# A change to a kernel

A Trainium2 kernel in raw Bass. Each change is traced through the code before it is run; then its result is given, and at the end why.

## The inputs

From the reference program:

~~~python
kernel_name = 'mk_decoder_postln_d1_seqx_r8_f940e2'
~~~

The reference program's inputs, by name, type and shape:

~~~text
x: float32 [16, 128, 256]
fside_S2_0: float32 [128]
ctx_2048: float32 [16, 128, 256]
L0_attn_wq: float32 [256, 256]
L0_attn_wk: float32 [256, 256]
L0_attn_wv: float32 [256, 256]
L0_attn_wo: float32 [256, 256]
L0_attn_fq1_w: float32 [16, 16]
L0_attn_fq1_b: float32 [16]
L0_attn_fq2_w: float32 [16, 16]
L0_attn_fq2_b: float32 [16]
L0_attn_fk1_w: float32 [16, 16]
L0_attn_fk1_b: float32 [16]
L0_attn_fk2_w: float32 [16, 16]
L0_attn_fk2_b: float32 [16]
L0_attn_norm_w: float32 [16]
L0_xattn_k: float32 [16, 256]
L0_ffn_gate_W_packed: int32 [2048, 128]
L0_ffn_gate_scales: float32 [2048, 8]
L0_ffn_up_W_packed: int32 [2048, 128]
L0_ffn_up_scales: float32 [2048, 8]
L0_ffn_down_W_packed: int32 [256, 1024]
L0_ffn_down_scales: float32 [256, 64]
~~~

## The kernel

This version passes the check below. Parts that the changes do not touch are left out, as marked.

~~~python
import concourse.bass as bass
from concourse import mybir
from contextlib import ExitStack
F32 = mybir.dt.float32
F32R = mybir.dt.float32r
I32 = mybir.dt.int32
ALU = mybir.AluOpType
ACT = mybir.ActivationFunctionType
AX = mybir.AxisListType
P = 128
B, S, D = 16, 128, 256
H, DK = 16, 16
NB = 4
G = B // NB
T = NB * S
KT = D // P
HT = 8
CH, CI = 16, 8
F = 2048
NT = F // P
QC = 256
NQ = F // QC
LN_EPS = 1e-5
RMS_EPS = 1e-5
def count(eng, sem, per_group, g, k):
    value = per_group * g + k
    if isinstance(value, int) and value <= 0:
        return
    eng.wait_ge(sem, value)
def decoder_layer(nc, x, xT, ctx, ctxT, wq, wk, wvT, woT, fT, bias, skip, toep,
                  gate_p, gate_s, up_p, up_s, down_p, down_s, out):
    x_v = x.rearrange("b t f -> t b f")
    out_v = out.rearrange("b t f -> t b f")
# ... lines 34 to 36 left out
    with ExitStack() as stack:
        def sb(name, shape, dt=F32):
            return stack.enter_context(nc.sbuf_tensor(name, shape, dt))
        def sem(name):
            return stack.enter_context(nc.semaphore(name))
# ... lines 42 to 44 left out
        ffn_hi = sb("ffn_hi", [P, 3, 2, F], F32R)
        ffn_lo = sb("ffn_lo", [P, 3, 2, F], F32R)
        toep_sb = sb("toep_sb", [P, CH, 2 * P])
        ident = sb("ident", [P, P])
        causal = sb("causal", [P, P])
        head_one = sb("head_one", [P, HT, DK])
        skip_mat = sb("skip_mat", [P, CH, CI])
        head_sel = sb("head_sel", [P, HT])
# ... lines 53 to 57 left out
        xT_sb = sb("xT_sb", [P, KT, T])
        x1T_sb = sb("x1T_sb", [P, KT, T])
        conv_sb = sb("conv_sb", [P, KT, NB, S])
        x_sb = sb("x_sb", [P, NB, D])
# ... lines 62 to 64 left out
        qT_sb = sb("qT_sb", [P, KT, T])
# ... lines 66 to 70 left out
        ctx_sb = sb("ctx_sb", [P, NB, D])
# ... lines 72 to 75 left out
        x2_sb = sb("x2_sb", [P, NB, D])
        qbd = sb("qbd", [P, 4, T])
        kv_sb = qbd[:, 0:2, :]
        z_sb = qbd[:, 2:4, :]
        psum = [stack.enter_context(nc.psum_tensor(f"bank{i}", [P, T], F32)) for i in range(8)]
# ... lines 81 to 86 stand in the diff
            "ld_fold", "ld_wo", "ld_toep", "ld_small", "ld_xT", "ld_x", "ld_ctxT", "ld_ctx", "stored")
        ld_w = sems("ld_w_even", "ld_w_odd")
        fold_mm, proj_mm, v_mm, s_mm, o_mm, ms_mm, rT_mm, wo_mm, x1T_mm = sems(
            "fold_mm", "proj_mm", "v_mm", "s_mm", "o_mm", "ms_mm", "rT_mm", "wo_mm", "x1T_mm")
        y_mm, cT_mm, skip_mm, x2T_mm, gate_mm, up_mm, down_mm = sems(
            "y_mm", "cT_mm", "skip_mm", "x2T_mm", "gate_mm", "up_mm", "down_mm")
        fold_ready, q2_ready, v_ready, sq_ready, wide_ready, rT_ready, x1T_ready = sems(
            "fold_ready", "q2_ready", "v_ready", "sq_ready", "wide_ready", "rT_ready", "x1T_ready")
        x2hi_ready, gelu_ready, ihi_ready, relu_ready, whi_ready = sems(
# ... lines 96 to 111 stand in the diff
                return early.enter_context(nc.sbuf_tensor(name, shape, dt))
            raw_w = sbe("raw_w", [P, 2, QC], I32)
            raw_s = sbe("raw_s", [P, 2, QC])
            code = sbe("code", [P, 2, QC], I32)
            sign = sbe("sign", [P, QC], I32)
            sgn_scale = sbe("sgn_scale", [P, 2, QC])
            relu4 = sbe("relu4", [P, 2, QC])
            relu6 = sbe("relu6", [P, 2, QC])
            weight = sbe("weight", [P, 2, QC])
        x2T_hi = sb("x2T_hi", [P, 2, T], F32R)
        x2T_lo = sb("x2T_lo", [P, 2, T], F32R)
        inter = sb("inter", [P, T])
        inter_hi = sb("inter_hi", [P, 2, T], F32R)
        inter_lo = sb("inter_lo", [P, 2, T], F32R)
# ... lines 126 to 130 left out
        def channels(tile, kt, h):
            return tile[:, kt, :].rearrange("p (b c) -> p b c", c=S)[:, :, h * CI:(h + 1) * CI]
        def pairs(tile, i):
            return tile[:, i, :].rearrange("p (k b j i) -> p k b j i", k=KT, b=NB, i=CI)
        units = [(m, c) for m in range(3) for c in range(NQ)]
# ... lines 136 to 177 stand in the diff
        block = stack.enter_context(nc.Block())
        @block.sync
        def _(sp):
            def load(g):
                tok, seq = (g * T, g * NB) if isinstance(g, int) else (sp.snap(g * T), sp.snap(g * NB))
                count(sp, proj_mm, 8, g, 0)
                sp.dma_start(xT_sb[:], xT_v[:, :, bass.ds(tok, T)]).then_inc(ld_xT, 16)
                if isinstance(g, int):
                    sp.wait_ge(fold_mm, 4)
                count(sp, z_ready, 16, g, 0)
                sp.dma_start(ctxT_sb[:], ctxT_v[:, :, bass.ds(tok, T)]).then_inc(ld_ctxT, 16)
# ... lines 189 to 198 stand in the diff
            sp.dma_start(raw_wq, wq.rearrange("(k p) n -> p k n", p=P)).then_inc(ld_fold, 16)
            sp.dma_start(raw_wk, wk.rearrange("(k p) n -> p k n", p=P)).then_inc(ld_fold, 16)
# ... lines 201 to 222 stand in the diff
            nc.gpsimd.memset(skip_mat[:], 1.0).then_inc(filled, 1)
            nc.gpsimd.memset(minus_half[:], -0.5).then_inc(filled, 1)
            nc.gpsimd.memset(v_sb[:], 0.0).then_inc(filled, 1)
            nc.gpsimd.memset(act_bias[:, 0:1], -0.5).then_inc(filled, 1)
            nc.gpsimd.memset(act_bias[:, 1:2], -1.5).then_inc(filled, 1)
            pool.wait_ge(filled, 8)
            masks = ((head_one, HT, DK), (skip_mat, CH, CI))
            for tile, n, w in masks:
                nc.gpsimd.affine_select(out=tile[:], in_=tile[:], compare_op=ALU.is_ge, fill=0.0, base=0,
                                        pattern=[[-w, n], [0, w]], channel_multiplier=1).then_inc(pool_mask, 1)
            pool.wait_ge(pool_mask, 2)
            for tile, n, w in masks:
                nc.gpsimd.affine_select(out=tile[:], in_=tile[:], compare_op=ALU.is_ge, fill=0.0, base=w - 1,
                                        pattern=[[w, n], [0, w]], channel_multiplier=-1).then_inc(const_ready, 1)
            nc.gpsimd.affine_select(out=ident[:], in_=ident[:], compare_op=ALU.not_equal, fill=1.0,
                                    base=0, pattern=[[-1, P]], channel_multiplier=1).then_inc(const_ready, 1)
            nc.gpsimd.affine_select(out=causal[:], in_=causal[:], compare_op=ALU.is_ge, fill=0.0,
                                    base=0, pattern=[[1, P]], channel_multiplier=-1).then_inc(const_ready, 1)
            def unpack(step):
                n = step - 1
                if n < 0 or n >= NU:
# ... lines 244 to 246 left out
                nc.gpsimd.tensor_tensor(relu6[:, n % 2], relu4[:, n % 2], relu6[:, n % 2], ALU.subtract)\
                    .then_inc(sum6_ready, 1)
                pool.wait_ge(sum6_ready, n + 1)
                pool.wait_ge(scale_ready, n + 1)
                if n >= 2:
                    pool.wait_ge(whi_ready, n - 1)
# ... lines 253 to 260 stand in the diff
                                        ALU.pow).then_inc(rms_ready, 1)
            def rstd(g, ln):
                count(pool, ve_ready[ln], 2, g, 2)
                nc.gpsimd.tensor_tensor(ve[:, ln, :], ve[:, ln, :], minus_half[:].broadcast_to([P, NB]),
                                        ALU.pow).then_inc(rstd_ready[ln], 1)
            def outproj(g, j):
                if j == 1:
                    rstd(g, 0)
            def x1T(g, _):
# ... lines 270 to 272 left out
                nc.gpsimd.tensor_tensor(prod_sb[:].rearrange("p k t -> p (k t)"),
                                        x_sb[:].rearrange("p b f -> p (b f)"),
                                        ctx_sb[:].rearrange("p b f -> p (b f)"), ALU.mult).then_inc(prod_ready, 1)
            def conv(g, h):
                if h == 0:
                    count(pool, ld_ctxT, 16, g, 16)
                    count(pool, x1T_ready, 2, g, 2)
                    count(pool, s_mm, 16, g, 16)
                if h >= 2:
                    count(pool, y_mm, 16, g, h - 1)
                for kt in range(KT):
# ... lines 284 to 300 stand in the diff
                act.wait_ge(fold_mm, i + 1)
                nc.scalar.activation(fold_w[:, i].rearrange("p k n -> p (k n)"), fb[i][:, :], ACT.Copy)\
                    .then_inc(fold_ready, 1)
            act.wait_ge(filled, 8)
            act.wait_ge(bd_ready, 1)
            def unpack(n):
                if n < NU:
                    act.wait_ge(code_ready, n + 1)
                    if n >= 2:
                        act.wait_ge(sum6_ready, n - 1)
                    nc.scalar.activation(relu4[:, n % 2], code[:, n % 2], ACT.Relu, bias=act_bias[:, 0:1],
                                         scale=0.125)\
                        .then_inc(relu_ready, 1)
                    if n >= 2:
# ... lines 315 to 324 stand in the diff
                    return
                is_q = p % 4 == 0
                count(act, proj_mm, 8, g, p + 1)
                count(act, qk_ready, 4, g, p // 2 - 1)
                if p < 4:
                    count(act, wo_mm, 2, g, 0)
                nc.scalar.activation(gate_q[:, (p // 2) % 2, :], fb[0][:, :], ACT.Identity,
                                     scale=DK ** -0.5 if is_q else 1.0,
                                     bias=b_small[:, 5:6] if is_q else b_small[:, 3:4]).then_inc(q2_ready, 1)
            def vproj(g, j):
                count(act, v_mm, 2, g, j + 1)
                count(act, o_mm, 16, g, 0)
# ... lines 337 to 352 stand in the diff
            def x1T(g, _):
# ... lines 354 to 366 stand in the diff
                    count(act, ilo_ready, NT, g, n)
                nc.scalar.activation(inter[:], gate_ps[:, :], ACT.Gelu_apprx_tanh).then_inc(gelu_ready, 1)
                count(act, inter_ready, NT, g, n + 1)
# ... lines 370 to 376 stand in the diff
            dve.wait_ge(const_ready, 4)
            for i in range(4):
                nc.vector.tensor_tensor(f_bd[:, i, :].rearrange("p (h e) -> p h e", e=DK), head_one[:],
                                        f_small[:, i, :].unsqueeze(1).broadcast_to([P, HT, DK]), ALU.mult)\
                    .then_inc(dve_const, 1)
            nc.vector.tensor_copy(head_sel[:], head_one[:, :, 0]).then_inc(dve_const, 1)
            nc.vector.tensor_scalar(skip_mat[:], skip_mat[:], skip_sb[:, 0:1], None, ALU.mult).then_inc(dve_const, 1)
            nc.vector.tensor_scalar(b_small[:, 5:6], b_small[:, 1:2], DK ** -0.5, None, ALU.mult).then_inc(bd_ready, 1)
            dve.wait_ge(ld_wo, 32)
            nc.vector.tensor_scalar(wo_sb[:], wo_sb[:], b_small[:, 4:5], None, ALU.mult).then_inc(dve_const, 1)
            dve.wait_ge(dve_const, 7)
            def unpack(n):
                if n < NU:
                    u, w = n // 2, n % 2
                    dve.wait_ge(ld_w[u % 2], 32 * (u // 2 + 1))
                    if n >= 2:
                        dve.wait_ge(relu_ready, 2 * n - 2)
                        dve.wait_ge(deq_ready, n - 1)
                    nc.vector.tensor_scalar(code[:, n % 2], raw_w[:, u % 2], 4 * w, 7, ALU.logical_shift_right,
                                            ALU.bitwise_and).then_inc(code_ready, 1)
                    if n:
                        dve.wait_ge(scale_ready, n)
                    nc.vector.tensor_scalar(sign[:], raw_w[:, u % 2], 4 * w, 8, ALU.logical_shift_right,
                                            ALU.bitwise_and).then_inc(sign_ready, 1)
                    dve.wait_ge(sign_ready, n + 1)
                    nc.vector.scalar_tensor_tensor(sgn_scale[:, n % 2], sign[:], 4.0, raw_s[:, u % 2],
                                                   ALU.subtract, ALU.mult).then_inc(scale_ready, 1)
                if 1 <= n <= NU:
                    q = n - 1
# ... lines 406 to 413 stand in the diff
                                            ffn_hi[:, m, w, c * QC:(c + 1) * QC].bitcast(F32), ALU.subtract)\
                        .then_inc(wlo_ready, 1)
            def proj(g, p):
                if p % 2 == 0:
                    return
                mt, is_q = p // 4, p % 4 == 1
                count(dve, proj_mm, 8, g, p + 1)
                count(dve, q2_ready, 4, g, p // 2 + 1)
                if is_q:
                    count(dve, on_ready, 2, g, 0)
                else:
                    count(dve, skip_mm, 2, g, 0)
# ... lines 426 to 441 stand in the diff
                count(dve, s_mm, 16, g, u + 1)
                count(dve, o_mm, 16, g, u - 1)
                nc.vector.tensor_tensor(sc_sb[:, u % 2], fb[u % 2][:, :].rearrange("p (h c) -> p h c", c=P),
                                        causal[:].unsqueeze(1).broadcast_to([P, 4, P]), ALU.mult).then_inc(sm_ready, 1)
            def rms(g, _):
# ... lines 447 to 452 stand in the diff
                    nc.vector.tensor_tensor(o_sb[:, mt, :], fb[2 + mt][:, :], fac_sb[:, mt, :], ALU.mult)\
                        .then_inc(on_ready, 1)
            def stats(g, ln, tile, j):
                for b in (2 * j, 2 * j + 1):
                    if b == 0 and ln < 2:
                        count(dve, ln_ready[ln], NB, g, 0)
                    if b == 2:
                        count(dve, st_ready[ln], NB, g, 2)
                    nc.vector.bn_stats(st[:, ln, b, :], tile[:, b, :]).then_inc(st_ready[ln], 1)
                if j == 0:
                    return
                for b in (0, 1):
                    nc.vector.bn_aggr(mv[:, ln, b, :], st[:, ln, b, :]).then_inc(mv_ready[ln], 1)
                count(dve, st_ready[ln], NB, g, 4)
                count(dve, mv_ready[ln], NB, g, 2)
                nc.vector.tensor_scalar(ve[:, ln, 0:2], mv[:, ln, 0:2, 1], LN_EPS, None, ALU.add).then_inc(ve_ready[ln], 1)
                for b in (2, 3):
                    nc.vector.bn_aggr(mv[:, ln, b, :], st[:, ln, b, :]).then_inc(mv_ready[ln], 1)
            def normalise(g, ln, tile, into):
                count(dve, mv_ready[ln], NB, g, NB)
                nc.vector.tensor_scalar(ve[:, ln, 2:4], mv[:, ln, 2:4, 1], LN_EPS, None, ALU.add).then_inc(ve_ready[ln], 1)
                count(dve, rstd_ready[ln], 1, g, 1)
                for b in range(NB):
                    nc.vector.tensor_scalar(into[:, b, :], tile[:, b, :], mv[:, ln, b, 0:1], ve[:, ln, b:b + 1],
                                            ALU.subtract, ALU.mult).then_inc(ln_ready[ln], 1)
            def outproj(g, j):
                count(dve, wo_mm, 2, g, j + 1)
                count(dve, ld_x, 16, g, 16)
                both = x_sb[:, 2 * j:2 * j + 2].rearrange("p b f -> p (b f)")
                nc.vector.tensor_tensor(both, fb[j][:, :], both, ALU.add).then_inc(y_ready[0], 1)
# ... lines 483 to 486 left out
            def conv(g, h):
                count(dve, y_mm, 16, g, h + 1)
                count(dve, ld_ctxT, 16, g, 16)
                if h >= 2:
                    count(dve, conv_ready, 16, g, h - 1)
                for lt in range(KT):
                    c_i = channels(ctxT_sb, lt, h).unsqueeze(2).broadcast_to([P, NB, CI, CI])
                    last = nc.vector.tensor_tensor(pairs(z_sb, h % 2)[:, lt],
                                                   fb[h % 2][:, :].rearrange("p (k b j i) -> p k b j i", k=KT, b=NB, i=CI)[:, lt],
                                                   c_i, ALU.mult)
                last.then_inc(z_ready, 1)
# ... lines 498 to 527 stand in the diff
                    nc.vector.tensor_tensor(both, down_ps[j][:, :], both, ALU.add).then_inc(y_ready[2], 1)
# ... lines 529 to 536 stand in the diff
            pe.wait_ge(dve_const, 7)
            for i in range(4):
                raw = raw_wq if i < 2 else raw_wk
                for kt in range(KT):
                    for mt in range(KT):
                        at = kt * D + mt * P
                        last = nc.tensor.matmul(fb[i][:, at:at + P], raw[:, mt, kt * P:(kt + 1) * P], f_bd[:, i, :],
                                                start=True, stop=True)
                last.then_inc(fold_mm, 1)
            pe.wait_ge(ld_wo, 32)
            def proj(g, p):
# ... lines 548 to 554 stand in the diff
                    count(pe, qk_ready, 4, g, p // 2)
                else:
                    count(pe, q2_ready, 4, g, p // 2)
                w = fold_w[:, 2 * is_k + (0 if first else 1)]
                for kt in range(KT):
                    last = nc.tensor.matmul(fb[first][:, :], w[:, kt, mt * P:(mt + 1) * P], xT_sb[:, kt, :],
                                            start=kt == 0, stop=kt == KT - 1)
                last.then_inc(proj_mm, 1)
            def vproj(g, j):
                if j == 0:
                    count(pe, half_ready, 2, g, 0)
                for b in (2 * j, 2 * j + 1):
                    for kt in range(KT):
                        last = nc.tensor.matmul(fb[2 + j][:, (b % 2) * D:(b % 2 + 1) * D],
                                                xT_sb[:, kt, b * S:(b + 1) * S], wv_sb[:, kt, :],
                                                start=kt == 0, stop=kt == KT - 1)
                last.then_inc(v_mm, 1)
            def score(g, u):
                if u < 16:
                    mt, hc, b = u // 8, u // 4 % 2, u % 4
# ... lines 575 to 579 left out
                    nc.tensor.matmul(fb[u % 2][:, :].rearrange("p (h c) -> p h c", c=P),
                                     kT_sb[:, mt, b * S:(b + 1) * S], qbd[:, :, b * S:(b + 1) * S],
                                     start=True, stop=True).then_inc(s_mm, 1)
                if u >= 1:
                    u -= 1
                    mt, hc, b = u // 8, u // 4 % 2, u % 4
                    count(pe, v_ready, 2, g, 2)
                    count(pe, sm_ready, 16, g, u + 1)
                    for k in range(4):
                        pair, odd = (4 * hc + k) // 2, k % 2
                        last = nc.tensor.matmul(fb[2 + mt][32 * pair:32 * pair + 32, b * S:(b + 1) * S],
# ... lines 591 to 597 stand in the diff
                    at = b * H + mt * HT
# ... lines 599 to 605 stand in the diff
                    for b in range(NB):
                        at = b * D + mt * P
                        last = nc.tensor.transpose(fb[mt][:, b * S:(b + 1) * S], wide[:, at:at + P], ident[:])
                    last.then_inc(rT_mm, 1)
            def outproj(g, j):
                count(pe, on_ready, 2, g, 2)
                for b in (2 * j, 2 * j + 1):
                    for kt in range(KT):
                        last = nc.tensor.matmul(fb[j][:, (b % 2) * D:(b % 2 + 1) * D],
                                                o_sb[:, kt, b * S:(b + 1) * S], wo_sb[:, kt, :],
                                                start=kt == 0, stop=kt == KT - 1)
                last.then_inc(wo_mm, 1)
            def x1T(g, _):
                count(pe, x1_ready, NB, g, NB)
                for j in range(KT):
                    for b in range(NB):
                        last = nc.tensor.transpose(fb[2 + j][:, b * S:(b + 1) * S], x_sb[:, b, j * P:(j + 1) * P],
                                                   ident[:])
                    last.then_inc(x1T_mm, 1)
            def conv(g, h):
                if h == 0 and isinstance(g, int):
                    pe.wait_ge(ld_toep, 16)
                count(pe, kv_ready, 32, g, 2 * h + 2)
                if h >= 2:
                    count(pe, z_ready, 16, g, h - 1)
                n = NB * CI * CI
                diag, off = toep_sb[:, h, 0:P], toep_sb[:, h, P:2 * P]
                kv = kv_sb[:, h % 2, :]
# ... lines 634 to 644 stand in the diff
                    for b in (2 * j, 2 * j + 1):
                        for lt in range(KT):
# ... lines 647 to 657 stand in the diff
                return nc.tensor.matmul(ps, w_hi, x_hi, start=False, stop=stop, skip_group_check=True)
            def down(g, n):
                count(pe, ihi_ready, NT, g, n + 1)
                count(pe, ilo_ready, NT, g, n + 1)
                cols = slice(n // 2 * D, (n // 2 + 1) * D)
                for b in range(NB):
                    toks = slice(b * S, (b + 1) * S)
                    last = split_mm(down_ps[b // 2][:, (b % 2) * D:(b % 2 + 1) * D],
                                    inter_hi[:, n % 2, toks], inter_lo[:, n % 2, toks],
                                    ffn_hi[:, 2, n % 2, cols], ffn_lo[:, 2, n % 2, cols],
                                    n == 0 and b % 2 == 0, n == NT - 1)
                last.then_inc(down_mm, 1)
            def ffn(g, n):
                if n == 0:
                    count(pe, x2hi_ready, 2, g, 2)
                    count(pe, x2lo_ready, 2, g, 2)
                cols = slice(n * P, (n + 1) * P)
                for m, ps, free, done in ((0, gate_ps, gelu_ready, gate_mm), (1, up_ps, inter_ready, up_mm)):
                    if n:
                        count(pe, free, NT, g, n)
                    for w in range(2):
                        last = split_mm(ps[:, :], ffn_hi[:, m, w, cols], ffn_lo[:, m, w, cols],
                                        x2T_hi[:, w, :], x2T_lo[:, w, :], w == 0, w == 1)
                    last.then_inc(done, 1)
                if n >= 1:
# ... lines 683 to 690 stand in the diff
    from concourse.bass_utils import run_bass_kernel_spmd
    a = {name.removeprefix("L0_"): np.asarray(v) for name, v in inputs.items()}
    heads = HT
    taps = a["xattn_k"]
    padded = np.concatenate([np.zeros((CH, P - 1), taps.dtype), taps], axis=1)
    toep = padded[:, P - 1 + np.arange(2 * P)[None, :] - np.arange(P)[:, None]]
    def by_input(packed):
        t = packed.reshape(NT // 2, P, 2, -1).transpose(3, 0, 2, 1)
# ... lines 699 to 731 left out
~~~

## The check

Each version is built for the chip and then run in the instruction-level simulator with its race detector on. The run must end, and the outputs must be finite and agree with the reference within bounds. A version can fail by a data race, a semaphore race, a deadlock, NaN or inf, wrong values, a read of memory that it has not written, or a refusal by the build. The simulator fills memory that was never written with NaN and refuses most reads of bytes that still belong to an earlier tile. The race detector takes semaphore waits and drains, with what follows from them, as order. Queue order serves between TensorE's matmuls and transposes, except in the row-tile case below; on another engine it does not order a compute instruction's write after an earlier compute instruction's read, whatever the distance. It also counts as data races, when nothing orders them, two engines on one PSUM bank and 32-partition quadrant, reads included; two matmuls from different row tiles of one tiling mode into one bank and quadrant; and two Pool instructions in which different Q7 cores both read or both write the same 16 partitions, the cores being counted from each operand's start partition. A wait on an engine's compute instruction covers its earlier compute instructions. Most reads of SBUF or PSUM bytes last written under another tensor's name are refused, padding included.

## Change 1, to the kernel above

~~~diff
--- before.py
+++ after.py
@@ -81,6 +81,7 @@
         fb = psum[0:4]
         gate_ps, up_ps = psum[4], psum[5]
         down_ps = psum[6:8]
+        skip_ps = x2T_ps = psum[4:6]
         def sems(*names):
             return [sem(n) for n in names]
         ld_fold, ld_wo, ld_toep, ld_small, ld_xT, ld_x, ld_ctxT, ld_ctx, stored = sems(
@@ -96,16 +97,15 @@
             "x2hi_ready", "gelu_ready", "ihi_ready", "relu_ready", "whi_ready")
         dve_const, bd_ready, qk_ready, qbd_ready, sm_ready, on_ready, z_ready, conv_ready = sems(
             "dve_const", "bd_ready", "qk_ready", "qbd_ready", "sm_ready", "on_ready", "z_ready", "conv_ready")
-        ms_ready, half_ready, sk_ready, x2lo_ready, inter_ready = sems(
-            "ms_ready", "half_ready", "sk_ready", "x2lo_ready", "inter_ready")
+        ms_ready, half_ready, sk_ready, x2lo_ready, inter_ready, ilo_ready = sems(
+            "ms_ready", "half_ready", "sk_ready", "x2lo_ready", "inter_ready", "ilo_ready")
         code_ready, sign_ready, scale_ready, sum4_ready, wlo_ready = sems(
             "code_ready", "sign_ready", "scale_ready", "sum4_ready", "wlo_ready")
         y_ready, st_ready, mv_ready, ve_ready, ln_ready = (
             sems(*[f"{n}{i}" for i in (1, 2, 3)]) for n in ("y_ready", "st_ready", "mv_ready", "ve_ready", "ln_ready"))
         x1_ready, x2_ready, res_ready = ln_ready
-        filled, const_ready, pool_mask, rms_ready, kv_ready, prod_ready, ilo_ready, sum6_ready, deq_ready = sems(
-            "filled", "const_ready", "pool_mask", "rms_ready", "kv_ready", "prod_ready", "ilo_ready",
-            "sum6_ready", "deq_ready")
+        filled, const_ready, pool_mask, rms_ready, kv_ready, prod_ready, sum6_ready, deq_ready = sems(
+            "filled", "const_ready", "pool_mask", "rms_ready", "kv_ready", "prod_ready", "sum6_ready", "deq_ready")
         rstd_ready = sems("rstd_ready1", "rstd_ready2", "rstd_ready3")
         with ExitStack() as early:
             def sbe(name, shape, dt=F32):
@@ -136,42 +136,39 @@
         NU = 2 * len(units)
         UPS = -(-NU // NT)
         packed = [(gate_p, gate_s), (up_p, up_s), (down_p, down_s)]
+        scores = [("score", u) for u in range(17)]
+        conv = [("conv", h) for h in range(CH)]
         slots = [[] for _ in range(NT)]
-        slots[0] = [("proj", 0), ("proj", 1)]
-        slots[1] = [("proj", 2), ("proj", 3), ("qbd", 0)]
-        slots[2] = [("vproj", 0), ("proj", 4), ("proj", 5)]
-        slots[3] = [("vproj", 1), ("proj", 6), ("proj", 7)]
-        scores = [("score", u) for u in range(16)]
-        slots[4] = scores[0:4] + [("qbd", 1)]
-        slots[5] = scores[4:8] + [("qbd", 2)]
-        slots[6] = scores[8:12] + [("qbd", 3)]
-        slots[7] = scores[12:16] + [("score", 16), ("square", 0), ("square", 1)]
-        slots[8] = [("rms", 0)]
-        slots[9] = [("outproj", 0), ("outproj", 1)]
-        slots[10] = [("x1T", 0)]
-        slots[11] = [("conv", h) for h in range(0, 4)]
-        slots[12] = [("conv", h) for h in range(4, 7)]
-        slots[13] = [("conv", h) for h in range(7, 10)]
-        slots[14] = [("conv", h) for h in range(10, 13)]
-        slots[15] = [("conv", h) for h in range(13, 16)]
+        slots[0] = scores[0:4] + [("spread", 1)]
+        slots[1] = scores[4:8] + [("spread", 2)]
+        slots[2] = scores[8:12] + [("spread", 3)]
+        slots[3] = scores[12:17] + [("squares", 0), ("squares", 1)]
+        slots[4] = [("sums", 0), ("sums", 1), ("rms", 0)]
+        slots[6] = [("wide", 0)]
+        slots[7] = [("factor", 0)]
+        slots[8] = [("outproj", 0), ("outproj", 1)]
+        slots[9] = [("x1T", 0)]
+        for n, (h0, h1) in enumerate(((0, 3), (3, 6), (6, 9), (9, 12), (12, 14), (14, 16))):
+            slots[10 + n] = conv[h0:h1]
         def run(stages, g, slot):
             for name, k in slots[slot]:
                 if name in stages:
                     stages[name](g, k)
-        def schedule(eng, front, finish, ffn, tail, unpack):
+        def schedule(eng, turn, front, ffn, tail, unpack):
+            turn(None, 0)
             for s in range(NT):
                 for n in range(UPS * s, UPS * (s + 1)):
                     unpack(n)
                 run(front, 0, s)
-            for n in range(UPS * NT, NU + 2):
+            for n in range(UPS * NT, NU + 3):
                 unpack(n)
-            finish(0)
             with eng.Fori(1, G) as g:
+                turn(g - 1, g)
                 for s in range(NT):
                     ffn(g - 1, s)
                     run(front, g, s)
                 tail(g - 1)
-                finish(g)
+            turn(G - 1, None)
             for s in range(NT):
                 ffn(G - 1, s)
             tail(G - 1)
@@ -189,10 +186,6 @@
                 count(sp, x2_ready, NB, g, 0)
                 sp.dma_start(x_sb[:], x_v[:, bass.ds(seq, NB), :]).then_inc(ld_x, 16)
                 sp.dma_start(ctx_sb[:], ctx_v[:, bass.ds(seq, NB), :]).then_inc(ld_ctx, 16)
-            def store(g):
-                at = sp.snap(g * NB) if not isinstance(g, int) else g * NB
-                count(sp, res_ready, NB, g, NB)
-                sp.dma_start(out_v[:, bass.ds(at, NB), :], x2_sb[:]).then_inc(stored, 16)
             sp.dma_start(f_small[:], fT.rearrange("n p e -> p n e")).then_inc(ld_small, 16)
             sp.dma_start(b_small[:, 0:5], bias).then_inc(ld_small, 16)
             sp.dma_start(skip_sb[:], skip).then_inc(ld_small, 16)
@@ -201,22 +194,23 @@
             sp.dma_start(wv_sb[:], wvT.rearrange("(k p) n -> p k n", p=P)).then_inc(ld_wo, 16)
             sp.dma_start(wo_sb[:], woT.rearrange("(k p) n -> p k n", p=P)).then_inc(ld_wo, 16)
             load(0)
+            def fetch(u):
+                m, c = units[u]
+                codes, scales = packed[m]
+                sp.dma_start(raw_w[:, u % 2, :], codes[:, c * QC:(c + 1) * QC]).then_inc(ld_w[u % 2], 16)
+                src = scales[:, c * QC:(c + 1) * QC].unsqueeze(1).broadcast_to([HT, P // HT, QC])
+                sp.dma_start(raw_s[:, u % 2, :], src).then_inc(ld_w[u % 2], 16)
+            fetch(0)
+            fetch(1)
             sp.dma_start(toep_sb[:], toep.rearrange("h p n -> p h n")).then_inc(ld_toep, 16)
+            for u in range(2, len(units)):
+                sp.wait_ge(scale_ready, 2 * u - 2)
+                fetch(u)
             with sp.Fori(1, G) as g:
                 load(g)
-                store(g - 1)
-            store(G - 1)
             sp.wait_ge(stored, 16 * G)
         @block.gpsimd
         def _(pool):
-            def fetch(u):
-                m, c = units[u]
-                codes, scales = packed[m]
-                pool.dma_start(raw_w[:, u % 2, :], codes[:, c * QC:(c + 1) * QC]).then_inc(ld_w[u % 2], 16)
-                src = scales[:, c * QC:(c + 1) * QC].unsqueeze(1).broadcast_to([HT, P // HT, QC])
-                pool.dma_start(raw_s[:, u % 2, :], src).then_inc(ld_w[u % 2], 16)
-            fetch(0)
-            fetch(1)
             nc.gpsimd.memset(ident[:], 0.0).then_inc(filled, 1)
             nc.gpsimd.memset(causal[:], 1.0).then_inc(filled, 1)
             nc.gpsimd.memset(head_one[:], 1.0).then_inc(filled, 1)
@@ -253,8 +247,6 @@
                     pool.wait_ge(wlo_ready, n - 1)
                 nc.gpsimd.tensor_tensor(weight[:, n % 2], relu6[:, n % 2], sgn_scale[:, n % 2], ALU.mult)\
                     .then_inc(deq_ready, 1)
-                if n % 2 and n // 2 + 2 < len(units):
-                    fetch(n // 2 + 2)
             def rms(g, _):
                 count(pool, ms_ready, 1, g, 1)
                 nc.gpsimd.tensor_tensor(inv_rms[:], inv_rms[:], minus_half[:].broadcast_to([P, NB * H]),
@@ -284,17 +276,16 @@
                     v_i = channels(x1T_sb, kt, h).unsqueeze(2).broadcast_to([P, NB, CI, CI])
                     c_j = channels(ctxT_sb, kt, h).unsqueeze(3).broadcast_to([P, NB, CI, CI])
                     nc.gpsimd.tensor_tensor(pairs(kv_sb, h % 2)[:, kt], v_i, c_j, ALU.mult).then_inc(kv_ready, 1)
-            def finish(g):
-                rstd(g, 1)
-            def ffn(g, n):
-                count(pool, ihi_ready, NT, g, n + 1)
-                if n >= 2:
-                    count(pool, down_mm, NT, g, n - 1)
-                nc.gpsimd.tensor_tensor(inter_lo[:, n % 2, :], inter[:], inter_hi[:, n % 2, :].bitcast(F32),
-                                        ALU.subtract).then_inc(ilo_ready, 1)
+            def turn(prev, _):
+                if prev is not None:
+                    rstd(prev, 1)
             def tail(g):
                 rstd(g, 2)
-            schedule(pool, {"rms": rms, "outproj": outproj, "x1T": x1T, "conv": conv}, finish, ffn, tail, unpack)
+                at = g * NB if isinstance(g, int) else pool.snap(g * NB)
+                count(pool, res_ready, NB, g, NB)
+                pool.dma_start(out_v[:, bass.ds(at, NB), :], x2_sb[:]).then_inc(stored, 16)
+            schedule(pool, turn, {"rms": rms, "outproj": outproj, "x1T": x1T, "conv": conv}, lambda g, n: None, tail,
+                     unpack)
         @block.scalar
         def _(act):
             for i in range(4):
@@ -315,10 +306,11 @@
                         act.wait_ge(deq_ready, n - 1)
                     nc.scalar.activation(relu6[:, n % 2], code[:, n % 2], ACT.Relu, bias=act_bias[:, 1:2],
                                          scale=0.25).then_inc(relu_ready, 1)
-                if 1 <= n <= NU:
-                    act.wait_ge(deq_ready, n)
-                    (m, c), w = units[(n - 1) // 2], (n - 1) % 2
-                    nc.scalar.activation(ffn_hi[:, m, w, c * QC:(c + 1) * QC], weight[:, (n - 1) % 2], ACT.Copy)\
+                if 2 <= n <= NU + 1:
+                    q = n - 2
+                    act.wait_ge(deq_ready, q + 1)
+                    (m, c), w = units[q // 2], q % 2
+                    nc.scalar.activation(ffn_hi[:, m, w, c * QC:(c + 1) * QC], weight[:, q % 2], ACT.Copy)\
                         .then_inc(whi_ready, 1)
             def proj(g, p):
                 if p % 2:
@@ -337,16 +329,28 @@
                 nc.scalar.activation(
                     v_sb[:, 2 * j:2 * j + 2].rearrange("p b t (w e) -> p (b t) w e", e=DK)[:, :, 0:3:2, :],
                     fb[2 + j][:, :].rearrange("p (n w e) -> p n w e", w=2, e=DK), ACT.Copy).then_inc(v_ready, 1)
-            def square(g, mt):
+            def spread(g, u):
+                mt, hc = u // 2, u % 2
+                count(act, qk_ready, 4, g, 2 * mt + 1)
+                count(act, s_mm, 16, g, 4 * u)
+                if u == 0:
+                    count(act, y_mm, 16, g, 0)
+                    count(act, conv_ready, 16, g, 0)
+                for k in range(4):
+                    h = 4 * hc + k
+                    last = nc.scalar.activation(qbd[:, k, :], qT_sb[:, mt, :], ACT.Copy, scale=head_sel[:, h:h + 1])
+                last.then_inc(qbd_ready, 1)
+            def squares(g, mt):
                 count(act, o_mm, 16, g, 8 * mt + 8)
                 count(act, qbd_ready, 4, g, 2 * mt + 2)
                 nc.scalar.activation(rms_sb[:, mt, :], fb[2 + mt][:, :], ACT.Square).then_inc(sq_ready, 1)
-            def rms(g, _):
+            def wide(g, _):
                 count(act, ms_mm, 2, g, 2)
                 count(act, rms_ready, 1, g, 1)
                 nc.scalar.activation(rms_sb[:].rearrange("p k (n e) -> p (k n) e", e=DK),
                                      inv_rms[:].unsqueeze(2).broadcast_to([P, NB * H, DK]), ACT.Copy)\
                     .then_inc(wide_ready, 1)
+            def factor(g, _):
                 for mt in range(KT):
                     count(act, rT_mm, 2, g, mt + 1)
                     nc.scalar.activation(fac_sb[:, mt, :], fb[mt][:, :], ACT.Copy).then_inc(rT_ready, 1)
@@ -354,13 +358,20 @@
                 for j in range(KT):
                     count(act, x1T_mm, 2, g, j + 1)
                     nc.scalar.activation(x1T_sb[:, j, :], fb[2 + j][:, :], ACT.Copy).then_inc(x1T_ready, 1)
-            def finish(g):
-                if isinstance(g, int):
-                    act.wait_ge(wlo_ready, NU)
-                count(act, up_mm, NT, g, 0)
-                for w in range(2):
-                    count(act, x2T_mm, 2, g, w + 1)
-                    nc.scalar.activation(x2T_hi[:, w, :], fb[w][:, :], ACT.Copy).then_inc(x2hi_ready, 1)
+            def turn(prev, g):
+                if g is not None:
+                    for p in range(8):
+                        proj(g, p)
+                    spread(g, 0)
+                    vproj(g, 0)
+                if prev is not None:
+                    if isinstance(prev, int):
+                        act.wait_ge(wlo_ready, NU)
+                    for w in range(2):
+                        count(act, x2T_mm, 2, prev, w + 1)
+                        nc.scalar.activation(x2T_hi[:, w, :], x2T_ps[w][:, :], ACT.Copy).then_inc(x2hi_ready, 1)
+                if g is not None:
+                    vproj(g, 1)
             def ffn(g, n):
                 count(act, gate_mm, NT, g, n + 1)
                 if n:
@@ -370,7 +381,8 @@
                 if n >= 2:
                     count(act, down_mm, NT, g, n - 1)
                 nc.scalar.activation(inter_hi[:, n % 2, :], inter[:], ACT.Copy).then_inc(ihi_ready, 1)
-            schedule(act, {"proj": proj, "vproj": vproj, "square": square, "rms": rms, "x1T": x1T}, finish, ffn, lambda g: None, unpack)
+            schedule(act, turn, {"spread": spread, "squares": squares, "wide": wide, "factor": factor, "x1T": x1T},
+                     ffn, lambda g: None, unpack)
         @block.vector
         def _(dve):
             dve.wait_ge(ld_small, 48)
@@ -406,8 +418,8 @@
                     dve.wait_ge(relu_ready, 2 * q + 1)
                     nc.vector.scalar_tensor_tensor(relu4[:, q % 2], code[:, q % 2], -0.125, relu4[:, q % 2],
                                                    ALU.mult, ALU.subtract).then_inc(sum4_ready, 1)
-                if n >= 2:
-                    q = n - 2
+                if n >= 3:
+                    q = n - 3
                     (m, c), w = units[q // 2], q % 2
                     dve.wait_ge(whi_ready, q + 1)
                     nc.vector.tensor_tensor(ffn_lo[:, m, w, c * QC:(c + 1) * QC], weight[:, q % 2],
@@ -426,16 +438,6 @@
                 nc.vector.scalar_tensor_tensor((qT_sb if is_q else kT_sb)[:, mt, :], fb[1][:, :],
                                                b_small[:, 0:1] if is_q else b_small[:, 2:3],
                                                gate_q[:, (p // 2) % 2, :], ALU.add, ALU.mult).then_inc(qk_ready, 1)
-            def spread(g, u):
-                mt, hc = u // 2, u % 2
-                count(dve, qk_ready, 4, g, 2 * mt + 1)
-                count(dve, s_mm, 16, g, 4 * u)
-                count(dve, y_mm, 16, g, 0)
-                count(dve, conv_ready, 16, g, 0)
-                for k in range(4):
-                    h = 4 * hc + k
-                    last = nc.vector.tensor_scalar(qbd[:, k, :], qT_sb[:, mt, :], head_sel[:, h:h + 1], None, ALU.mult)
-                last.then_inc(qbd_ready, 1)
             def score(g, u):
                 if u == 16:
                     return
@@ -447,6 +449,7 @@
                 count(dve, ms_mm, 2, g, 2)
                 nc.vector.tensor_scalar(inv_rms[:], fb[0][:, 0:NB * H], 1.0 / DK, RMS_EPS, ALU.mult, ALU.add)\
                     .then_inc(ms_ready, 1)
+            def factor(g, _):
                 count(dve, qk_ready, 4, g, 4)
                 for mt in range(KT):
                     count(dve, rT_ready, 2, g, mt + 1)
@@ -498,30 +501,52 @@
                 count(dve, z_ready, 16, g, h + 1)
                 nc.vector.tensor_reduce(conv_sb[:, :, :, h * CI:(h + 1) * CI], pairs(z_sb, h % 2), AX.X, ALU.add)\
                     .then_inc(conv_ready, 1)
-            def finish(g):
-                for j in range(2):
-                    both = x_sb[:, 2 * j:2 * j + 2].rearrange("p b f -> p (b f)")
-                    ctx2 = ctx_sb[:, 2 * j:2 * j + 2].rearrange("p b f -> p (b f)")
-                    count(dve, skip_mm, 2, g, j + 1)
-                    nc.vector.tensor_tensor(ctx2, fb[j][:, :], ctx2, ALU.mult).then_inc(sk_ready, 1)
-                    count(dve, cT_mm, 2, g, j + 1)
-                    nc.vector.tensor_tensor(both, fb[2 + j][:, :], both, ALU.add).then_inc(half_ready, 1)
-                    count(dve, half_ready, 2, g, j + 1)
-                    count(dve, sk_ready, 2, g, j + 1)
-                    nc.vector.tensor_tensor(both, both, ctx2, ALU.add).then_inc(y_ready[1], 1)
-                    count(dve, y_ready[1], 2, g, j + 1)
-                    stats(g, 1, x_sb, j)
-                count(dve, stored, 16, g, 0)
-                normalise(g, 1, x_sb, x2_sb)
-                for w in range(2):
-                    count(dve, x2hi_ready, 2, g, w + 1)
-                    nc.vector.tensor_tensor(x2T_lo[:, w, :], fb[w][:, :], x2T_hi[:, w, :].bitcast(F32), ALU.subtract)\
-                        .then_inc(x2lo_ready, 1)
+            def x2_half(g, j):
+                both = x_sb[:, 2 * j:2 * j + 2].rearrange("p b f -> p (b f)")
+                ctx2 = ctx_sb[:, 2 * j:2 * j + 2].rearrange("p b f -> p (b f)")
+                count(dve, skip_mm, 2, g, j + 1)
+                nc.vector.tensor_tensor(ctx2, skip_ps[j][:, :], ctx2, ALU.mult).then_inc(sk_ready, 1)
+                count(dve, cT_mm, 2, g, j + 1)
+                nc.vector.tensor_tensor(both, fb[2 + j][:, :], both, ALU.add).then_inc(half_ready, 1)
+                count(dve, half_ready, 2, g, j + 1)
+                count(dve, sk_ready, 2, g, j + 1)
+                nc.vector.tensor_tensor(both, both, ctx2, ALU.add).then_inc(y_ready[1], 1)
+                count(dve, y_ready[1], 2, g, j + 1)
+                stats(g, 1, x_sb, j)
+            def turn(prev, g):
+                if prev is not None:
+                    x2_half(prev, 0)
+                if g is not None:
+                    proj(g, 1)
+                if prev is not None:
+                    x2_half(prev, 1)
+                if g is not None:
+                    proj(g, 3)
+                if prev is not None:
+                    count(dve, stored, 16, prev, 0)
+                    normalise(prev, 1, x_sb, x2_sb)
+                if g is not None:
+                    proj(g, 5)
+                    proj(g, 7)
+                if prev is not None:
+                    for w in range(2):
+                        count(dve, x2hi_ready, 2, prev, w + 1)
+                        nc.vector.tensor_tensor(x2T_lo[:, w, :], x2T_ps[w][:, :], x2T_hi[:, w, :].bitcast(F32),
+                                                ALU.subtract).then_inc(x2lo_ready, 1)
+            def split(g, n):
+                count(dve, ihi_ready, NT, g, n + 1)
+                if n >= 2:
+                    count(dve, down_mm, NT, g, n - 1)
+                nc.vector.tensor_tensor(inter_lo[:, n % 2, :], inter[:], inter_hi[:, n % 2, :].bitcast(F32),
+                                        ALU.subtract).then_inc(ilo_ready, 1)
             def ffn(g, n):
+                if n:
+                    split(g, n - 1)
                 count(dve, up_mm, NT, g, n + 1)
                 count(dve, gelu_ready, NT, g, n + 1)
                 nc.vector.tensor_tensor(inter[:], up_ps[:, :], inter[:], ALU.mult).then_inc(inter_ready, 1)
             def tail(g):
+                split(g, NT - 1)
                 count(dve, down_mm, NT, g, NT)
                 for j in range(2):
                     both = x2_sb[:, 2 * j:2 * j + 2].rearrange("p b f -> p (b f)")
@@ -529,8 +554,8 @@
                     count(dve, y_ready[2], 2, g, j + 1)
                     stats(g, 2, x2_sb, j)
                 normalise(g, 2, x2_sb, x2_sb)
-            schedule(dve, {"proj": proj, "qbd": spread, "score": score, "rms": rms, "outproj": outproj, "conv": conv},
-                     finish, ffn, tail, unpack)
+            schedule(dve, turn, {"score": score, "rms": rms, "factor": factor, "outproj": outproj, "conv": conv}, ffn,
+                     tail, unpack)
         @block.tensor
         def _(pe):
             pe.wait_ge(ld_fold, 32)
@@ -548,7 +573,7 @@
                 mt, is_k, first = p // 4, p % 4 // 2, p % 2
                 if p == 0:
                     count(pe, ld_xT, 16, g, 16)
-                    count(pe, x2lo_ready, 2, g, 0)
+                    count(pe, z_ready, 16, g, 0)
                     if isinstance(g, int):
                         pe.wait_ge(fold_ready, 4)
                 if first:
@@ -591,7 +616,7 @@
                                                 v_sb[:, b, 4 * mt + pair, DK * odd:DK * odd + 2 * DK],
                                                 sc_sb[:, u % 2, k, :], start=odd == 0, stop=odd == 1)
                     last.then_inc(o_mm, 1)
-            def square(g, mt):
+            def sums(g, mt):
                 count(pe, sm_ready, 16, g, 16)
                 count(pe, sq_ready, 2, g, mt + 1)
                 for b in range(NB):
@@ -599,7 +624,7 @@
                     last = nc.tensor.matmul(fb[0][:, at:at + HT], rms_sb[:, mt, b * S:(b + 1) * S], head_sel[:],
                                             start=True, stop=True)
                 last.then_inc(ms_mm, 1)
-            def rms(g, _):
+            def factor(g, _):
                 count(pe, wide_ready, 1, g, 1)
                 wide = rms_sb[:].rearrange("p k t -> p (k t)")
                 for mt in range(KT):
@@ -634,11 +659,10 @@
                 nc.tensor.matmul(fb[h % 2][:, 0:n], diag, kv[:, 0:n], start=True, stop=True)
                 nc.tensor.matmul(fb[h % 2][:, n:2 * n], off, kv[:, 0:n], start=True, stop=False)
                 nc.tensor.matmul(fb[h % 2][:, n:2 * n], diag, kv[:, n:2 * n], start=False, stop=True).then_inc(y_mm, 1)
-            def finish(g):
+            def conv_out(g):
                 count(pe, prod_ready, 1, g, 1)
                 for j in range(2):
-                    count(pe, z_ready, 16, g, 16)
-                    nc.tensor.matmul(fb[j][:, :], skip_mat[:].rearrange("p h i -> p (h i)"), prod_sb[:, j, :],
+                    nc.tensor.matmul(skip_ps[j][:, :], skip_mat[:].rearrange("p h i -> p (h i)"), prod_sb[:, j, :],
                                      start=True, stop=True).then_inc(skip_mm, 1)
                 count(pe, conv_ready, 16, g, 16)
                 for j in range(2):
@@ -647,11 +671,24 @@
                             at = (b % 2) * D + lt * P
                             last = nc.tensor.transpose(fb[2 + j][:, at:at + P], conv_sb[:, lt, b, :], ident[:])
                     last.then_inc(cT_mm, 1)
+            def x2T(g):
+                count(pe, sk_ready, 2, g, 2)
                 count(pe, x2_ready, NB, g, NB)
                 for w in range(2):
                     for b in range(NB):
-                        last = nc.tensor.transpose(fb[w][:, b * S:(b + 1) * S], x2_sb[:, b, w::2], ident[:])
+                        last = nc.tensor.transpose(x2T_ps[w][:, b * S:(b + 1) * S], x2_sb[:, b, w::2], ident[:])
                     last.then_inc(x2T_mm, 1)
+            def turn(prev, g):
+                if prev is not None:
+                    conv_out(prev)
+                if g is not None:
+                    for p in range(8):
+                        proj(g, p)
+                    vproj(g, 0)
+                if prev is not None:
+                    x2T(prev)
+                if g is not None:
+                    vproj(g, 1)
             def split_mm(ps, w_hi, w_lo, x_hi, x_lo, start, stop):
                 nc.tensor.matmul(ps, w_hi, x_lo, start=start, stop=False, skip_group_check=True)
                 nc.tensor.matmul(ps, w_lo, x_hi, start=False, stop=False, skip_group_check=True)
@@ -683,8 +720,8 @@
                     down(g, n - 1)
             def tail(g):
                 down(g, NT - 1)
-            schedule(pe, {"proj": proj, "vproj": vproj, "score": score, "square": square, "rms": rms,
-                          "outproj": outproj, "x1T": x1T, "conv": conv}, finish, ffn, tail, lambda n: None)
+            schedule(pe, turn, {"score": score, "sums": sums, "factor": factor, "outproj": outproj, "x1T": x1T,
+                                "conv": conv}, ffn, tail, lambda n: None)
 def kernel(**inputs):
     import numpy as np
     import concourse.bacc as bacc
~~~

### Trace

**Step 1. Hunks in order.**
- PSUM: `skip_ps = x2T_ps = psum[4:6]`, so the skip product and the x2 transpose move from banks 0 and 1 to banks 4 and 5 (`gate_ps`, `up_ps`).
- Semaphores: `ilo_ready` is regrouped, with no change in number.
- Slots: the proj and vproj stages leave the slots. A new `turn(prev, g)` runs the end of group g-1 together with the projections of g.
- The unpack tail runs to `NU + 3`.
- SP: `fetch` moves here and paces on `scale_ready`; `store` leaves SP.
- Pool: loses `fetch` and `inter_lo`, and gains the store in `tail`.
- ACT: the whi copy lags by two; gains `spread`; `squares`/`wide`/`factor` are split out; `turn` is new.
- DVE: the wlo lag is three; loses `spread`; `factor` is split out; gains `x2_half`, `turn` and `split`.
- PE: proj p=0 waits `z_ready` instead of `x2lo_ready`; `sums`, `factor`, `conv_out`, `x2T` and `turn` are new.

**Step 2. Banks 4 and 5.** Can `conv_out(prev)` overwrite a bank still being read? Its last readers are the gelu on ACT and `inter[:]` on DVE for FFN step 15 of the group before. PE's `down(g, NT - 1)` waited `ihi_ready` and `ilo_ready` at 16, and both follow those reads. `x2T` then waits `count(pe, sk_ready, 2, g, 2)`, after DVE's reads of both skip banks. FFN step 0 waits `x2hi_ready` and `x2lo_ready` at 2. These banks are ordered.

**Step 3. Banks 0 to 3 in the turn.** proj 0 for g=1 waits `z_ready` 16, after DVE's last read of banks 0 and 1. vproj 0 waits `half_ready` 2*g, which is 2 for g=1, so DVE has read both `fb[2]` and `fb[3]`. The first score's guard on banks 0 and 1 lies in left-out lines.

**Step 4. Removed `wlo_ready` wait.** `if isinstance(prev, int): act.wait_ge(wlo_ready, NU)` is now emitted only for `turn(G - 1, None)`, because `g - 1` in the loop is symbolic. Can ACT write `x2T_hi` over the early buffers too soon? With 24 units, NU=48 and UPS=3; DVE's last wlo is q=47 at n=50, ahead of `turn(0, 1)` in DVE's program. `x2T` on PE waits `x2_ready` 4 from DVE's normalise, a later DVE instruction, and ACT waits `x2T_mm`. A wait on an engine's compute instruction covers its earlier compute instructions, so the missing line is replaced by this chain. PE's reads of `ffn_lo` lie behind the same chain. The removed `up_mm` wait is likewise covered by `x2T_mm`, which comes later on PE than the FFN reads.

**Step 5. `spread` on ACT.** It writes `qbd`, which overlays `kv_sb` and `z_sb`. For u=0 it waits `y_mm` 16g, `conv_ready` 16g and `s_mm` 16g. Operand `head_sel` comes from DVE before `bd_ready`, which ACT waits on at the start. Input `qT_sb` is covered by `qk_ready` at 4g+1, and at 4g+3 for mt=1. The Trainium skill's ScalarE page allows a `[128,1]` pointer scale, so the operand form is legal.

**Step 6. `split` on DVE.** split(n-1) sits in front of `inter(n)`. It waits `ihi_ready` n; ACT's `ihi(n-1)` needs `inter_ready` n, given by DVE's preceding ffn call. PE's `down(n-1)` comes after up(n), and ACT's gelu(n) waits `ilo_ready` n, so no cycle closes. At n=15 the tail calls `split(g, NT - 1)` before waiting `down_mm` 16.

**Step 7. Turn deadlock, g=1.** PE: conv_out(0), proj 0 to 7, vproj 0, x2T(0), vproj 1. DVE: half 0, proj 1, half 1, proj 3, normalise, proj 5, proj 7. PE's proj 7 needs `qk_ready` 4g+3, from DVE proj 5 after the normalise. The normalise needs Pool's `rstd(0, 1)` and `stored` 0, neither of which waits on proj 7. ACT takes proj, spread 0, vproj 0, x2T_hi, vproj 1, in an order matching PE. It runs through.

**Step 8. `xT_sb` reuse.** The moved reads are `xT_sb[:, kt, b * S:(b + 1) * S]` in `vproj`. Who protects them from the next load? SP's line is `count(sp, proj_mm, 8, g, 0)`, followed at once by `sp.dma_start(xT_sb[:], ...)`. Before the change, vproj 0 and 1 stood in slots 2 and 3 ahead of proj 6 and 7, so the eighth `proj_mm` covered them. Now PE runs `for p in range(8): proj(g, p)`, then `vproj(g, 0)`, `x2T(prev)`, `vproj(g, 1)`. The eighth increment therefore precedes every vproj read.

**Step 9. First trip, load(1).** It waits `proj_mm` 8. SP has already passed `sp.wait_ge(scale_ready, 2 * u - 2)` for u=23, which is 44. DVE gives increment 44 in unpack(43), in slot 14, after its scores of group 0. Those waited `s_mm`, which comes after vproj(0, 1) on PE. This trip is ordered by the fetch pacing.

**Step 10. Middle trip, load(2).** The latest of the earlier waits on SP are load(1)'s: `z_ready` 16 and `x2_ready` 4, both from the end of group 0. Could `x2_ready` 4 cover them? It comes from DVE's normalise(0), which precedes DVE proj 5, hence PE's proj 7 and both vprojs. No wait on `v_mm` or anything later stands before the DMA. A DMA write and PE reads of the same bytes are unordered; load(3) behind `proj_mm` 24 repeats it.

**Step 11. Remaining places.** `x_sb` and `ctx_sb` reload only after `x2_ready` of the earlier group; x2_half's reads of `ctx_sb` precede that normalise on DVE. `ctxT_sb` waits `z_ready` 16g, behind `y_mm` and so behind Pool's kv reads. Pool's store waits `res_ready`, and the next normalise waits `stored`. Fetch u waits `scale_ready` 2u-2, after both readers of its raw half.

**Step 12. Weighing.** The one fault found is the unordered overwrite of `xT_sb` by load(2) against vproj(1, 0) and vproj(1, 1). The missing edge exists on every schedule, so the race detector should report it. Wrong or mixed value rows would be only its consequence. The build and group 0 show no earlier stop, so the forecast is a data race.

Verdict before the run: it fails with a data race (chance of passing: 4 in 100).

### Result

The version failed with a data race.

~~~text
RaceCondition: Single-core race (core 0)
WRITE(xT_sb) without proper synchronization with prior op READ(xT_sb) which is PE instruction #227, but this WRITE is only synchronized with PE instructions through #226. The current op is SDMA packets on HWDGE queue of SP (qSPDynamicHW) engines 0,1,2,3,4,5,6,7,8,9,10,11,12,13,14,15 (#64 on engine 0).
Prior Instruction I-3341 :  PE Matmult wait:S[half_ready]>=R[PE_tmp_3338] out=[dt.float32@bank2_set:[[512, 128], [1, 256]]] in=[dt.float32@wv_sb_set:[[512, 128], [1, 256]], dt.float32@xT_sb_set:[[1024, 128], [1, 128]]] start_tensor_calc=True stop_tensor_calc=False tile_size=(128, 128) tile_position=(0, 0) 
Current Instruction I-147 :  SP DMACopy out=[dt.float32@xT_sb_set:[[1024, 128], [512, 2], [1, 512]], R64[SP_bcreg0_lo:SP_bcreg0_hi]] in=[dt.float32@in_xT_set:R[SP_tmp_145][[2048, 128], [262144, 2], [1, 512]], R64[SP_bcreg0_lo:SP_bcreg0_hi]] queue=qSPDynamicHW mode=Copy oob_is_err=True cce_op=AluOpType.bypass single_packet=False ant_dge_precooked=True  update:S[ld_xT]+=16
~~~

## Trying a fix

Step 10 found this fault: SP instruction I-147 writes `xT_sb` covered only through PE #226, `proj_mm`'s last increment, while #227, waiting on `half_ready`, is `vproj`'s first read. The load needs an edge after `vproj(g, 1)`; `v_mm`, two per group, supplies it.

~~~diff
--- before.py
+++ after.py
@@ -178,5 +178,5 @@
             def load(g):
                 tok, seq = (g * T, g * NB) if isinstance(g, int) else (sp.snap(g * T), sp.snap(g * NB))
-                count(sp, proj_mm, 8, g, 0)
+                count(sp, v_mm, 2, g, 0)
                 sp.dma_start(xT_sb[:], xT_v[:, :, bass.ds(tok, T)]).then_inc(ld_xT, 16)
                 if isinstance(g, int):
~~~

`v_mm` at 2*g completes with `vproj(g-1, 1)`, behind all eight `proj` calls and both `vproj` calls on PE, so every reader of `xT_sb` is covered. The load waits longer, but that `vproj` needs only `ld_xT` from the previous load, so no cycle closes. Later `v_mm` increments follow the counted ones on PE. A later fault hidden in the first looped FFN or in left-out aliases remains the main risk. Chance of passing: 88 in 100.

The patched version passed the check.

The run confirms that the `v_mm` wait orders `xT_sb`'s reload; the patched version was not run on a chip. The patch cures the fault and keeps the change. The load no longer overlaps `vproj` or the `x2T(prev)` between the two `vproj` calls; with this order of stages, one `xT_sb` and one DMA for all of it, it could not correctly start sooner, since `vproj(g, 1)` still reads `xT_sb` after them. The forecast's "needs only `ld_xT` from the previous load" is false: `vproj(g, 0)` also waits `half_ready`, and `vproj(g, 1)` stands behind `x2T(prev)`, which waits `sk_ready` and `x2_ready`. No cycle closed.

## Why change 1 failed

The rule, from the check, is that a wait on an engine's compute instruction covers its earlier compute instructions, and nothing after it. Before the change both vprojs stood in slots 2 and 3, ahead of the last projections, so the old wait protected the reload.

A chip could be harmed too: per the Trainium skill's overview, engines synchronise only through semaphores, so the load could replace rows that `vproj` still reads.

The trace in hindsight. Steps 8 to 10 decided it, and they hold: the last projection's increment precedes both vprojs, load(1) is covered by the fetch pacing, and load(2) is the first unordered write.

Recounted: 2*23-2 = 44, given in unpack(43) in slot 14; 8*2 = 16; the last wlo, q=47, at n=50. Step 3 left the first score's guard on banks 0 and 1 to left-out lines; the pass of the patched version, which differs in one wait, raised no fault there in the simulator. The same pass supports the closures of steps 2, 4 to 7 and 11 in the simulator. The trace named no second fault, and the run showed none.

To carry over. When stages are reordered on an engine, check for each buffer reload whether its waits still cover the last reader of that buffer: through an increment by that reader or, where the reader is a compute instruction, by a later compute instruction or drain of its engine, or through a chain of waits that leads back to one. Test a loop trip where no one-time prologue wait covers for it.
